# Recommender scoring with gathered embeddings, two cross layers and an MLP

A Trainium2 kernel in raw Bass, and a series of changes to it. Each change is traced through the code, then its result is given.

The kernel scores 2048 user and item pairs in 8 blocks of 256 rows; each block has two units, one gathered from the user table and one from the item table. The tensor engine transposes a unit into PSUM bank `tp[k % 2]`, the scalar engine rounds it to `xT_hi` and later copies it whole to `xT`, and the vector engine writes the remainder `xT_lo`. Layers 1 and 2 multiply split high and low parts, with the layer 1 bias folded through `w2` into `b2_folded`. Dot products with `cw1`, `cw2` and `Wo` give the cross part, and layer 3 adds the deep part. Each engine runs its own instruction stream, and counting semaphores alone order the streams.

## The reference

~~~python
import numpy as np
import jax
import jax.numpy as jnp
def _softmax(x, axis=-1):
    return jax.nn.softmax(x, axis=axis)
def _gelu(x):
    return jax.nn.gelu(x, approximate=True)
def _silu(x):
    return jax.nn.silu(x)
def _sigmoid(x):
    return jax.nn.sigmoid(x)
def _layernorm(x, axis=-1, eps=1e-05):
    m = jnp.mean(x, axis=axis, keepdims=True)
    v = jnp.var(x, axis=axis, keepdims=True)
    return (x - m) / jnp.sqrt(v + eps)
def _scatter_add(tgt, idx, src, axis=0):
    return tgt.at[idx].add(src)
def _segment_sum(src, seg, n):
    return jax.ops.segment_sum(src, seg, n)
kernel_name = 'mk_rec_standalone_d1_rec_r8_6b59be'
def setup_inputs(seed: int=0):
    np.random.seed(seed)
    _w = jnp.asarray
    def _rec_inputs():
        import jax
        import jax.numpy as jnp
        _rk = jax.random.key(seed)
        r_user = jax.random.randint(jax.random.fold_in(_rk, 1), (2048,), 72, 499949, jnp.int32)
        r_item = jax.random.randint(jax.random.fold_in(_rk, 2), (2048,), 13, 99986, jnp.int32)
        return (r_user, r_item)
    r_user, r_item = _rec_inputs()
    def _L0_rec_setup():
        import jax, jax.numpy as jnp
        import numpy as np
        B = 2048
        USER_NUM = 62500
        ITEM_NUM = 12500
        D = 512
        DEEP = [512, 256, 128, 64]
        key = jax.random.key(seed)
        ks = jax.random.split(key, 12)
        s = 0.02
        inp = {'user': jax.random.randint(ks[0], (B,), 0, USER_NUM, dtype=jnp.int64 if jax.config.jax_enable_x64 else jnp.int32), 'item': jax.random.randint(ks[1], (B,), 0, ITEM_NUM, dtype=jnp.int64 if jax.config.jax_enable_x64 else jnp.int32), 'user_emb': jax.random.normal(ks[2], (USER_NUM, D // 2), dtype=jnp.float32) * s, 'item_emb': jax.random.normal(ks[3], (ITEM_NUM, D // 2), dtype=jnp.float32) * s, 'cw1': jax.random.normal(ks[4], (D,), dtype=jnp.float32) * s, 'cw2': jax.random.normal(ks[5], (D,), dtype=jnp.float32) * s, 'dW1': jax.random.normal(ks[6], (DEEP[0], DEEP[1]), dtype=jnp.float32) * s, 'db1': jnp.zeros((DEEP[1],), dtype=jnp.float32), 'dW2': jax.random.normal(ks[7], (DEEP[1], DEEP[2]), dtype=jnp.float32) * s, 'db2': jnp.zeros((DEEP[2],), dtype=jnp.float32), 'dW3': jax.random.normal(ks[8], (DEEP[2], DEEP[3]), dtype=jnp.float32) * s, 'db3': jnp.zeros((DEEP[3],), dtype=jnp.float32), 'Wo': jax.random.normal(ks[9], (D + DEEP[3], 1), dtype=jnp.float32) * s, 'bo': jnp.zeros((1,), dtype=jnp.float32)}
        return inp
    _L0_rec_all = _L0_rec_setup()
    _L0_rec_in = {k: v for k, v in _L0_rec_all.items() if k in ('user_emb', 'item_emb', 'cw1', 'cw2', 'dW1', 'db1', 'dW2', 'db2', 'dW3', 'db3', 'Wo', 'bo')}
    del _L0_rec_all
    return {'r_user': r_user, 'r_item': r_item, 'L0_rec_user_emb': _L0_rec_in['user_emb'], 'L0_rec_item_emb': _L0_rec_in['item_emb'], 'L0_rec_cw1': _L0_rec_in['cw1'], 'L0_rec_cw2': _L0_rec_in['cw2'], 'L0_rec_dW1': _L0_rec_in['dW1'], 'L0_rec_db1': _L0_rec_in['db1'], 'L0_rec_dW2': _L0_rec_in['dW2'], 'L0_rec_db2': _L0_rec_in['db2'], 'L0_rec_dW3': _L0_rec_in['dW3'], 'L0_rec_db3': _L0_rec_in['db3'], 'L0_rec_Wo': _L0_rec_in['Wo'], 'L0_rec_bo': _L0_rec_in['bo']}
def reference(r_user, r_item, L0_rec_user_emb, L0_rec_item_emb, L0_rec_cw1, L0_rec_cw2, L0_rec_dW1, L0_rec_db1, L0_rec_dW2, L0_rec_db2, L0_rec_dW3, L0_rec_db3, L0_rec_Wo, L0_rec_bo):
    import jax
    import jax.numpy as jnp
    def _L0_rec_ref(user, item, user_emb, item_emb, cw1, cw2, dW1, db1, dW2, db2, dW3, db3, Wo, bo):
        import jax, jax.numpy as jnp
        import numpy as np
        B = 2048
        USER_NUM = 62500
        ITEM_NUM = 12500
        D = 512
        DEEP = [512, 256, 128, 64]
        ue = user_emb[user]
        ie = item_emb[item]
        x0 = jnp.concatenate([ue, ie], axis=-1)
        x1 = x0 * (x0 @ cw1)[:, None] + x0
        x2 = x0 * (x1 @ cw2)[:, None] + x1
        h = jax.nn.relu(x0 @ dW1 + db1)
        h = jax.nn.relu(h @ dW2 + db2)
        h = jax.nn.relu(h @ dW3 + db3)
        out = jnp.concatenate([x2, h], axis=-1) @ Wo + bo
        return out.reshape(-1)
    y = _L0_rec_ref(r_user, r_item, L0_rec_user_emb, L0_rec_item_emb, L0_rec_cw1, L0_rec_cw2, L0_rec_dW1, L0_rec_db1, L0_rec_dW2, L0_rec_db2, L0_rec_dW3, L0_rec_db3, L0_rec_Wo, L0_rec_bo)
    return y
_drawn_inputs = setup_inputs
def setup_inputs(seed=0):
    import zlib
    import numpy as np
    out = dict(_drawn_inputs(seed))
    spreads = {'L0_rec_db1': (0.0, 0.1), 'L0_rec_db2': (0.0, 0.1), 'L0_rec_db3': (0.0, 0.1)}
    factors = {'L0_rec_cw1': 27.056, 'L0_rec_cw2': 5.045, 'L0_rec_dW1': 8.0, 'L0_rec_dW2': 8.0}
    for name, (base, spread) in spreads.items():
        noise = np.random.default_rng([zlib.crc32(name.encode()), seed]).standard_normal(out[name].shape)
        drawn = base * np.exp(spread * noise) if base else spread * noise
        out[name] = jnp.asarray(drawn.astype(out[name].dtype))
    for name, factor in factors.items():
        out[name] = (out[name] * factor).astype(out[name].dtype)
    return out
~~~

## The kernel

This version passes the check below.

~~~python
from contextlib import ExitStack
import concourse.bass as bass
from concourse import mybir
P = 128
def recommender(nc, user_ids, item_ids, user_emb, item_emb, cw1, cw2,
                dW1, db1, dW2, db2, dW3, db3, Wo, bo, scores):
    f32, f32r, i32 = mybir.dt.float32, mybir.dt.float32r, mybir.dt.int32
    ALU, ACT = mybir.AluOpType, mybir.ActivationFunctionType
    BATCH = user_ids.shape[0]
    HALF = user_emb.shape[1]
    D = 2 * HALF
    H1, H2, H3 = dW1.shape[1], dW2.shape[1], dW3.shape[1]
    TILES = BATCH // P
    S = 2
    N = S * P
    BLOCKS = TILES // S
    CH = HALF // P
    C1 = D // P
    C2 = H1 // P
    UNITS = 2 * BLOCKS
    TABLES = (user_emb, item_emb)
    DOTS = 3
    WARM_UP = 14
    Q = 32
    with ExitStack() as ctx:
        def sb(name, shape, dt=f32):
            return ctx.enter_context(nc.sbuf_tensor(name, shape, dt))
        def psum(name):
            return ctx.enter_context(nc.psum_tensor(name, [P, 512], f32))
        def sem(name):
            return ctx.enter_context(nc.semaphore(name))
        ids = sb("ids", [P, 2, TILES], i32)
        wrap = sb("wrap", [P, 2, TILES])
        wrapped = sb("wrapped", [P, 2, TILES])
        row_ids = sb("row_ids", [P, 2, TILES], i32)
        x = sb("x", [P, UNITS, S, HALF])
        xT = sb("xT", [P, UNITS, CH, N])
        xT_hi = sb("xT_hi", [P, UNITS, CH, N], f32r)
        xT_lo = sb("xT_lo", [P, UNITS, CH, N], f32r)
        w1 = sb("w1", [P, C1, H1])
        w1_hi = sb("w1_hi", [P, C1, H1], f32r)
        w1_lo = sb("w1_lo", [P, C1, H1], f32r)
        w2 = sb("w2", [P, C2, H2])
        w2_hi = sb("w2_hi", [P, C2, H2], f32r)
        w2_lo = sb("w2_lo", [P, C2, H2], f32r)
        w3 = sb("w3", [P, H3])
        R_DOT, R_B1, R_B2, R_B3, R_WOH = 0, DOTS * C1, DOTS * C1 + C2, DOTS * C1 + C2 + 1, DOTS * C1 + C2 + 2
        ROWS = R_WOH + 1
        vec_rows = sb("vec_rows", [P, P])
        vec = sb("vec", [P, ROWS])
        neg_b1 = sb("neg_b1", [P, C2])
        b2_folded = sb("b2_folded", [P, 1])
        bo_all = sb("bo_all", [P, 1])
        dot_w = sb("dot_w", [P, C1, Q])
        woh = sb("woh", [P, Q])
        ident = sb("ident", [P, P])
        h1_hi = sb("h1_hi", [P, 2, C2, N], f32r)
        h1_lo = sb("h1_lo", [P, 2, C2, N], f32r)
        h2 = sb("h2", [P, 2, N])
        h3 = sb("h3", [P, 2, N])
        dots = sb("dots", [P, 2, P])
        parts = sb("parts", [P, BLOCKS, S, 2, 4])
        both = sb("both", [P, TILES, 4])
        cross2 = sb("cross2", [P, TILES])
        cross = sb("cross", [P, TILES])
        score = sb("score", [P, TILES])
        tp = [psum("tp0"), psum("tp1")]
        h1p = [[psum(f"h1p{buf}{n}") for n in range(C2)] for buf in range(2)]
        h23_bank, dot_bank = psum("h23_bank"), psum("dot_bank")
        h2p, h3p = h23_bank[:, 0:N], h23_bank[:, N:N + P]
        last_part = h23_bank[:, N + P:N + P + S]
        dotp, dotTp = dot_bank[:, 0:P], dot_bank[:, P:2 * P]
        ids_landed = [sem("user_ids_landed"), sem("item_ids_landed")]
        vec_landed, w1_landed = sem("vec_landed"), sem("w1_landed")
        w2_landed, w3_landed, bo_landed = sem("w2_landed"), sem("w3_landed"), sem("bo_landed")
        x_landed = [sem(f"x_landed{k}") for k in range(UNITS)]
        wrap_done, ids_ready = sem("wrap_done"), sem("ids_ready")
        vec_zeroed = sem("vec_zeroed")
        zeroed, ident_zeroed, ident_ready = sem("zeroed"), sem("ident_zeroed"), sem("ident_ready")
        vecT_done, vec_ready, cols_ready = sem("vecT_done"), sem("vec_ready"), sem("cols_ready")
        fold_done, b2_ready = sem("fold_done"), sem("b2_ready")
        w1_hi_ready, w1_lo_ready = sem("w1_hi_ready"), sem("w1_lo_ready")
        w2_hi_ready, w2_lo_ready = sem("w2_hi_ready"), sem("w2_lo_ready")
        xT_done, hi_ready, whole_ready, lo_ready = sem("xT_done"), sem("hi_ready"), sem("whole_ready"), sem("lo_ready")
        h1_done, h1_hi_ready, h1_lo_ready = sem("h1_done"), sem("h1_hi_ready"), sem("h1_lo_ready")
        h2_done, h2_ready, h3_done = sem("h2_done"), sem("h2_ready"), sem("h3_done")
        h3a_ready, h3b_ready = sem("h3a_ready"), sem("h3b_ready")
        dots_done, dots_ready, dotsT_done, parts_ready = sem("dots_done"), sem("dots_ready"), sem("dotsT_done"), sem("parts_ready")
        both_ready, cross2_ready, cross_ready, score_ready = sem("both_ready"), sem("cross2_ready"), sem("cross_ready"), sem("score_ready")
        last_part_done, stored = sem("last_part_done"), sem("stored")
        block = ctx.enter_context(nc.Block())
        @block.sync
        def _(sp):
            sp.dma_start(ids[:, 0, :], user_ids.rearrange("(p t) -> p t", t=TILES)).then_inc(ids_landed[0], 16)
            sp.dma_start(ids[:, 1, :], item_ids.rearrange("(p t) -> p t", t=TILES)).then_inc(ids_landed[1], 16)
            sp.dma_start(w1[:, :, :], dW1.rearrange("(c p) n -> p c n", p=P)).then_inc(w1_landed, 16)
            row = lambda v: v.rearrange("(r n) -> r n", n=P)
            sp.wait_ge(vec_zeroed, 1)
            sp.dma_start(vec_rows[R_B1:R_B2, :], row(db1)).then_inc(vec_landed, 16)
            sp.dma_start(vec_rows[R_B2:R_B3, :], row(db2)).then_inc(vec_landed, 16)
            sp.dma_start(vec_rows[R_DOT:R_DOT + C1, :], row(cw1)).then_inc(vec_landed, 16)
            sp.dma_start(vec_rows[R_DOT + C1:R_DOT + 2 * C1, :], row(cw2)).then_inc(vec_landed, 16)
            sp.dma_start(vec_rows[R_DOT + 2 * C1:R_B1, :], Wo[0:D, :].rearrange("(r n) o -> r (n o)", n=P)).then_inc(vec_landed, 16)
            sp.dma_start(vec_rows[R_B3:R_WOH, :].rearrange("a (r n) -> a r n", n=H3),
                         db3.rearrange("(a r n) -> a r n", a=1, r=1).to_broadcast([1, P // H3, H3])).then_inc(vec_landed, 16)
            sp.dma_start(vec_rows[R_WOH:ROWS, 0:H3], Wo[D:D + H3, :].rearrange("(r n) o -> r (n o)", n=H3)).then_inc(vec_landed, 16)
            sp.dma_start(w2[:, :, :], dW2.rearrange("(c p) n -> p c n", p=P)).then_inc(w2_landed, 16)
            sp.dma_start(w3[:, :], dW3).then_inc(w3_landed, 16)
            sp.dma_start(bo_all[:, :], bo.rearrange("(a n) -> a n", a=1).to_broadcast([P, 1])).then_inc(bo_landed, 16)
            sp.wait_ge(score_ready, 2)
            sp.dma_start(scores.rearrange("(p t) -> p t", t=TILES), score[:, :]).then_inc(stored, 16)
            sp.wait_ge(stored, 16)
        @block.gpsimd
        def _(pool):
            pool.memset(ident[:, :], 0.0).then_inc(ident_zeroed, 1)
            pool.wait_ge(ident_zeroed, 1)
            pool.affine_select(out=ident[:, :], in_=ident[:, :], compare_op=ALU.not_equal, fill=1.0,
                               base=0, pattern=[[-1, P]], channel_multiplier=1).then_inc(ident_ready, 1)
            for k in range(UNITS):
                if k < 2:
                    pool.wait_ge(ids_ready, k + 1)
                for s in range(S):
                    t = (k // 2) * S + s
                    pool.indirect_dma_start(
                        out=x[:, k, s, :], out_offset=None, in_=TABLES[k % 2],
                        in_offset=bass.IndirectOffsetOnAxis(ap=row_ids[:, k % 2, t:t + 1], axis=0),
                    ).then_inc(x_landed[k], 16)
        @block.scalar
        def _(act):
            act.preload_act_table(ACT.Relu)
            act.wait_ge(w1_landed, 16)
            nc.scalar.activation(w1_hi[:, :, :], w1[:, :, :], ACT.Copy).then_inc(w1_hi_ready, 1)
            def hi_of(k):
                act.wait_ge(xT_done, k + 1)
                nc.scalar.activation(xT_hi[:, k, :, :], tp[k % 2][:, :], ACT.Copy).then_inc(hi_ready, 1)
            def whole_of(k):
                act.wait_ge(lo_ready, k + 1)
                nc.scalar.activation(xT[:, k, :, :], tp[k % 2][:, :], ACT.Copy).then_inc(whole_ready, 1)
            def keep_h2(b):
                act.wait_ge(h2_done, b + 1)
                if b == 0:
                    act.wait_ge(b2_ready, 1)
                if b >= 2:
                    act.wait_ge(h3_done, b - 1)
                nc.scalar.activation(h2[:, b % 2, :], h2p[:, 0:N], ACT.Relu, bias=b2_folded[:, 0:1]).then_inc(h2_ready, 1)
            def keep_h3_first(b):
                act.wait_ge(h3_done, b + 1)
                if b == 0:
                    act.wait_ge(zeroed, 4)
                if b >= 2:
                    act.wait_ge(dots_done, b - 1)
                nc.scalar.activation(h3[0:H3, b % 2, 0:P], h3p[0:H3, 0:P], ACT.Relu,
                                     bias=vec[0:H3, R_B3:R_B3 + 1]).then_inc(h3a_ready, 1)
            def keep_dots(b):
                act.wait_ge(dots_done, b + 1)
                if b >= 2:
                    act.wait_ge(dotsT_done, b - 1)
                nc.scalar.activation(dots[:, b % 2, :], dotp[:, 0:P], ACT.Copy).then_inc(dots_ready, 1)
            hi_of(0)
            act.wait_ge(w2_landed, 16)
            nc.scalar.activation(w2_hi[:, :, :], w2[:, :, :], ACT.Copy).then_inc(w2_hi_ready, 1)
            whole_of(0)
            for b in range(BLOCKS):
                if b >= 2:
                    keep_dots(b - 2)
                hi_of(2 * b + 1)
                if b >= 1:
                    keep_h2(b - 1)
                whole_of(2 * b + 1)
                if b + 1 < BLOCKS:
                    hi_of(2 * b + 2)
                if b >= 1:
                    keep_h3_first(b - 1)
                if b + 1 < BLOCKS:
                    whole_of(2 * b + 2)
            keep_dots(BLOCKS - 2)
            keep_dots(BLOCKS - 1)
            keep_h2(BLOCKS - 1)
            keep_h3_first(BLOCKS - 1)
        @block.vector
        def _(dve):
            nc.vector.memset(vec_rows[:, :], 0.0).then_inc(vec_zeroed, 1)
            nc.vector.memset(dot_w[:, :, :], 0.0).then_inc(zeroed, 1)
            nc.vector.memset(woh[:, :], 0.0).then_inc(zeroed, 1)
            for buf in range(2):
                nc.vector.memset(h3[H3:P, buf, :], 0.0).then_inc(zeroed, 1)
            for table in range(2):
                rows = TABLES[table].shape[0]
                dve.wait_ge(ids_landed[table], 16)
                nc.vector.tensor_scalar(wrap[:, table, :], ids[:, table, :], 0.0, float(rows),
                                        ALU.is_lt, ALU.mult).then_inc(wrap_done, 1)
                dve.wait_ge(wrap_done, 2 * table + 1)
                nc.vector.tensor_tensor(wrapped[:, table, :], wrap[:, table, :], ids[:, table, :], ALU.add).then_inc(wrap_done, 1)
                dve.wait_ge(wrap_done, 2 * table + 2)
                nc.vector.tensor_scalar(row_ids[:, table, :], wrapped[:, table, :], 0.0, float(rows - 1),
                                        ALU.max, ALU.min).then_inc(ids_ready, 1)
            def lo_of(k):
                dve.wait_ge(hi_ready, k + 1)
                nc.vector.tensor_tensor(xT_lo[:, k, :, :], tp[k % 2][:, :].rearrange("p (c n) -> p c n", c=CH),
                                        xT_hi[:, k, :, :].bitcast(f32), ALU.subtract).then_inc(lo_ready, 1)
            dve.wait_ge(w1_hi_ready, 1)
            nc.vector.tensor_tensor(w1_lo[:, :, :], w1[:, :, :], w1_hi[:, :, :].bitcast(f32), ALU.subtract).then_inc(w1_lo_ready, 1)
            dve.wait_ge(vecT_done, 1)
            nc.vector.tensor_copy(vec[:, :], h2p[:, 0:ROWS]).then_inc(vec_ready, 1)
            dve.wait_ge(vec_ready, 1)
            dve.wait_ge(zeroed, 4)
            nc.vector.tensor_copy(dot_w[:, :, 0:DOTS],
                                  vec[:, R_DOT:R_B1].rearrange("p (i c) -> p c i", c=C1)).then_inc(cols_ready, 1)
            nc.vector.tensor_copy(woh[:, DOTS:DOTS + 1], vec[:, R_WOH:ROWS]).then_inc(cols_ready, 1)
            nc.vector.tensor_scalar(neg_b1[:, :], vec[:, R_B1:R_B2], -1.0, None, ALU.mult).then_inc(cols_ready, 1)
            dve.wait_ge(cols_ready, 3)
            lo_of(0)
            dve.wait_ge(w2_hi_ready, 1)
            nc.vector.tensor_tensor(w2_lo[:, :, :], w2[:, :, :], w2_hi[:, :, :].bitcast(f32), ALU.subtract).then_inc(w2_lo_ready, 1)
            def keep_h1(b):
                for n in range(C2):
                    if n == C2 - 1 and b == BLOCKS - 1:
                        keep_parts(b - 1)
                    dve.wait_ge(h1_done, C2 * b + n + 1)
                    if b >= 2:
                        dve.wait_ge(h2_done, b - 1)
                    nc.vector.tensor_scalar(h1_hi[:, b % 2, n, :], h1p[b % 2][n][:, 0:N], neg_b1[:, n:n + 1], None,
                                            ALU.max).then_inc(h1_hi_ready, 1)
                    dve.wait_ge(h1_hi_ready, C2 * b + n + 1)
                    nc.vector.scalar_tensor_tensor(h1_lo[:, b % 2, n, :], h1p[b % 2][n][:, 0:N], neg_b1[:, n:n + 1],
                                                   h1_hi[:, b % 2, n, :].bitcast(f32),
                                                   ALU.max, ALU.subtract).then_inc(h1_lo_ready, 1)
            def keep_h3_second(b):
                dve.wait_ge(h3_done, b + 1)
                if b >= 2:
                    dve.wait_ge(dots_done, b - 1)
                nc.vector.tensor_scalar(h3[0:H3, b % 2, P:N], h3p[H3:P, 0:P], vec[H3:P, R_B3:R_B3 + 1], 0.0,
                                        ALU.add, ALU.max).then_inc(h3b_ready, 1)
            def keep_parts(b):
                dve.wait_ge(dotsT_done, b + 1)
                nc.vector.tensor_copy(parts[:, b, :, :, :],
                                      dotTp[:, 0:P].rearrange("p (s h q) -> p s h q", s=S, h=2)[:, :, :, 0:4]).then_inc(parts_ready, 1)
            lo_of(1)
            dve.wait_ge(fold_done, 1)
            nc.vector.tensor_tensor(b2_folded[:, :], h3p[:, 0:1], vec[:, R_B2:R_B3], ALU.add).then_inc(b2_ready, 1)
            for b in range(BLOCKS):
                if b >= 2:
                    keep_parts(b - 2)
                if b >= 1:
                    lo_of(2 * b + 1)
                if b >= 1:
                    keep_h3_second(b - 1)
                if b + 1 < BLOCKS:
                    lo_of(2 * b + 2)
                keep_h1(b)
            keep_parts(BLOCKS - 1)
            dve.wait_ge(parts_ready, BLOCKS)
            of_tile = parts[:, :, :, :, :].rearrange("p b s h i -> p (b s) h i")
            nc.vector.tensor_tensor(both[:, :, :], of_tile[:, :, 0, :], of_tile[:, :, 1, :], ALU.add).then_inc(both_ready, 1)
            dve.wait_ge(both_ready, 1)
            nc.vector.scalar_tensor_tensor(cross2[:, :], both[:, :, 1], 1.0, both[:, :, 2], ALU.add, ALU.mult).then_inc(cross2_ready, 1)
            dve.wait_ge(cross2_ready, 1)
            nc.vector.scalar_tensor_tensor(cross[:, :], both[:, :, 0], 1.0, cross2[:, :], ALU.add, ALU.mult).then_inc(cross_ready, 1)
            dve.wait_ge(cross_ready, 1)
            dve.wait_ge(bo_landed, 16)
            nc.vector.scalar_tensor_tensor(score[:, :], both[:, :, 3], bo_all[:, 0:1], cross[:, :], ALU.add, ALU.add).then_inc(score_ready, 1)
            keep_h3_second(BLOCKS - 1)
            dve.wait_ge(last_part_done, 1)
            dve.wait_ge(score_ready, 1)
            nc.vector.tensor_tensor(score[:, TILES - S:TILES], score[:, TILES - S:TILES], last_part, ALU.add).then_inc(score_ready, 1)
        @block.tensor
        def _(pe):
            mm = nc.tensor.matmul
            def vectors_to_columns():
                pe.wait_ge(vec_landed, 16 * 7)
                nc.tensor.transpose(h2p[:, 0:P], vec_rows[:, :], ident[:, :]).then_inc(vecT_done, 1)
            def fold_b1():
                pe.wait_ge(vec_ready, 1)
                pe.wait_ge(w2_landed, 16)
                for c in range(C2):
                    last = mm(h3p, w2[:, c, :], vec[:, R_B1 + c:R_B1 + c + 1].to_broadcast([P, P]), start=(c == 0), stop=(c == C2 - 1))
                last.then_inc(fold_done, 1)
            def transpose_unit(k):
                pe.wait_ge(x_landed[k], 16 * S)
                if k >= 2:
                    pe.wait_ge(whole_ready, k - 1)
                for s in range(S):
                    for c in range(CH):
                        last = nc.tensor.transpose(tp[k % 2][:, c * N + s * P:c * N + (s + 1) * P],
                                                   x[:, k, s, c * P:(c + 1) * P], ident[:, :])
                last.then_inc(xT_done, 1)
            def layer1_half(b, table):
                k = 2 * b + table
                pe.wait_ge(hi_ready, k + 1)
                for n in range(C2):
                    if table == 1 and n == C2 - 1 and b == BLOCKS - 1:
                        last_dot(b - 1)
                    if table == 0 and b >= 2:
                        pe.wait_ge(h1_lo_ready, C2 * (b - 2) + n + 1)
                    cols = slice(n * P, (n + 1) * P)
                    out = h1p[b % 2][n][:, 0:N]
                    for c in range(CH):
                        wc = table * CH + c
                        mm(out, w1_hi[:, wc, cols], xT_hi[:, k, c, :], start=(wc == 0), stop=False)
                        mm(out, w1_lo[:, wc, cols], xT_hi[:, k, c, :], start=False, stop=False)
                    pe.wait_ge(lo_ready, k + 1)
                    for c in range(CH):
                        wc = table * CH + c
                        last = mm(out, w1_hi[:, wc, cols], xT_lo[:, k, c, :], start=False, stop=(wc == C1 - 1))
                    if table == 1:
                        last.then_inc(h1_done, 1)
            def layer2(b):
                if b == 0:
                    pe.wait_ge(w2_lo_ready, 1)
                    pe.wait_ge(b2_ready, 1)
                else:
                    pe.wait_ge(h3a_ready, b)
                    pe.wait_ge(h3b_ready, b)
                for c in range(C2):
                    pe.wait_ge(h1_hi_ready, C2 * b + c + 1)
                    mm(h2p, w2_hi[:, c, :], h1_hi[:, b % 2, c, :], start=(c == 0), stop=False)
                    mm(h2p, w2_lo[:, c, :], h1_hi[:, b % 2, c, :], start=False, stop=False)
                    pe.wait_ge(h1_lo_ready, C2 * b + c + 1)
                    last = mm(h2p, w2_hi[:, c, :], h1_lo[:, b % 2, c, :], start=False, stop=(c == C2 - 1))
                last.then_inc(h2_done, 1)
            def dot_products(b):
                if b == 0:
                    pe.wait_ge(cols_ready, 3)
                else:
                    pe.wait_ge(parts_ready, b)
                pe.wait_ge(whole_ready, 2 * b + 2)
                for c in range(CH):
                    for s in range(S):
                        for table in range(2):
                            q = Q * (2 * s + table)
                            last = mm(dotp[q:q + Q, 0:P], dot_w[:, table * CH + c, :],
                               xT[:, 2 * b + table, c, s * P:(s + 1) * P],
                               start=(c == 0), stop=(c == CH - 1 and (table == 1 or b == BLOCKS - 1)))
                if b == BLOCKS - 1:
                    last.then_inc(dots_done, 1)
            def layer3(b):
                if b == 0:
                    pe.wait_ge(w3_landed, 16)
                pe.wait_ge(h2_ready, b + 1)
                for s in range(S):
                    last = mm(h3p[s * H3:(s + 1) * H3, 0:P], w3[:, :], h2[:, b % 2, s * P:(s + 1) * P], start=True, stop=True)
                last.then_inc(h3_done, 1)
            def last_dot(b):
                pe.wait_ge(h3a_ready, b + 1)
                pe.wait_ge(h3b_ready, b + 1)
                for s in range(S):
                    q = Q * 2 * s
                    last = mm(dotp[q:q + Q, 0:P], woh[:, :], h3[:, b % 2, s * P:(s + 1) * P], start=False, stop=True)
                last.then_inc(dots_done, 1)
            def dots_to_rows(b):
                pe.wait_ge(dots_ready, b + 1)
                nc.tensor.transpose(dotTp[:, 0:P], dots[:, b % 2, :], ident[:, :]).then_inc(dotsT_done, 1)
            pe.wait_ge(ident_ready, 1)
            def keep_warm(n):
                for _ in range(n):
                    mm(dotp, ident[:, :], ident[:, :], start=True, stop=True)
            keep_warm(WARM_UP)
            vectors_to_columns()
            transpose_unit(0)
            keep_warm(3)
            transpose_unit(1)
            pe.wait_ge(w1_lo_ready, 1)
            for b in range(BLOCKS):
                layer1_half(b, 0)
                if b >= 2:
                    dots_to_rows(b - 2)
                if b == 0:
                    fold_b1()
                else:
                    transpose_unit(2 * b + 1)
                    layer2(b - 1)
                    dot_products(b - 1)
                if b + 1 < BLOCKS:
                    transpose_unit(2 * b + 2)
                if b >= 1:
                    layer3(b - 1)
                layer1_half(b, 1)
                if 1 <= b < BLOCKS - 1:
                    last_dot(b - 1)
            dots_to_rows(BLOCKS - 2)
            dot_products(BLOCKS - 1)
            layer2(BLOCKS - 1)
            dots_to_rows(BLOCKS - 1)
            layer3(BLOCKS - 1)
            pe.wait_ge(h3a_ready, BLOCKS)
            pe.wait_ge(h3b_ready, BLOCKS)
            for s in range(S):
                last = mm(last_part[:, s:s + 1], h3[:, (BLOCKS - 1) % 2, s * P:(s + 1) * P], woh[:, DOTS:DOTS + 1], start=True, stop=True)
            last.then_inc(last_part_done, 1)
INPUTS = ["r_user", "r_item", "L0_rec_user_emb", "L0_rec_item_emb", "L0_rec_cw1", "L0_rec_cw2",
          "L0_rec_dW1", "L0_rec_db1", "L0_rec_dW2", "L0_rec_db2", "L0_rec_dW3", "L0_rec_db3",
          "L0_rec_Wo", "L0_rec_bo"]
def kernel(**inputs):
    import numpy as np
    import concourse.bacc as bacc
    from concourse.bass_utils import run_bass_kernel_spmd
    nc = bacc.Bacc("TRN2", target_bir_lowering=False, num_devices=1)
    arrays = {name: np.ascontiguousarray(inputs[name]) for name in INPUTS}
    args = [nc.dram_tensor(name, a.shape, mybir.dt.from_np(a.dtype), kind="ExternalInput").ap()
            for name, a in arrays.items()]
    batch = arrays["r_user"].shape[0]
    scores = nc.dram_tensor("scores", (batch,), mybir.dt.float32, kind="ExternalOutput").ap()
    recommender(nc, *args, scores)
    ran = run_bass_kernel_spmd(nc, [arrays], core_ids=[0])
    return ran.results[0]["scores"]
~~~

## The check

Each version is built for the chip and then run in the instruction-level simulator with its race detector on. The run must end, and the outputs must be finite and agree with the reference within bounds. A version can fail by a data race (a PSUM bank conflict among them), a semaphore race, a deadlock, NaN or inf, wrong values, a read of memory that it has not written, or a refusal by the build. The simulator fills memory that was never written with NaN and refuses most reads of bytes that still belong to an earlier tile.

## Change 1, to the kernel above

~~~diff
--- before.py
+++ after.py
@@ -287,21 +287,18 @@
             def layer1_half(b, table):
                 k = 2 * b + table
                 pe.wait_ge(hi_ready, k + 1)
+                pe.wait_ge(lo_ready, k + 1)
                 for n in range(C2):
                     if table == 1 and n == C2 - 1 and b == BLOCKS - 1:
                         last_dot(b - 1)
                     if table == 0 and b >= 2:
                         pe.wait_ge(h1_lo_ready, C2 * (b - 2) + n + 1)
                     cols = slice(n * P, (n + 1) * P)
-                    out = h1p[b % 2][n][:, 0:N]
                     for c in range(CH):
                         wc = table * CH + c
-                        mm(out, w1_hi[:, wc, cols], xT_hi[:, k, c, :], start=(wc == 0), stop=False)
-                        mm(out, w1_lo[:, wc, cols], xT_hi[:, k, c, :], start=False, stop=False)
-                    pe.wait_ge(lo_ready, k + 1)
-                    for c in range(CH):
-                        wc = table * CH + c
-                        last = mm(out, w1_hi[:, wc, cols], xT_lo[:, k, c, :], start=False, stop=(wc == C1 - 1))
+                        mm(h1p[b % 2][n][:, 0:N], w1_hi[:, wc, cols], xT_hi[:, k, c, :], start=(wc == 0), stop=False)
+                        mm(h1p[b % 2][n][:, 0:N], w1_hi[:, wc, cols], xT_lo[:, k, c, :], start=False, stop=False)
+                        last = mm(h1p[b % 2][n][:, 0:N], w1_lo[:, wc, cols], xT_hi[:, k, c, :], start=False, stop=(wc == C1 - 1))
                     if table == 1:
                         last.then_inc(h1_done, 1)
             def layer2(b):
~~~

The change moves layer1_half's wait on lo_ready ahead of its column loop and issues each chunk's three matmuls together, with the w1_lo product last. Two things are to be checked: whether lo_of(k) can reach its increment of lo_ready without needing any matmul now queued behind that wait, and whether each h1p group still has one start matmul first and its last product before h1_done.

`lo_of(k)` waits for `hi_ready` at k + 1, raised by `hi_of(k)` after unit k is transposed. Units 0 and 1 are transposed before the block loop, unit 2b + 1 earlier in trip b, and unit 2b + 2 in trip b, one trip before `layer1_half(b + 1, 0)`. Ahead of these `lo_of` calls the vector engine holds `keep_parts(b - 2)`, `keep_h1(b - 1)` and `keep_h3_second(b - 1)`. They need `dots_to_rows(b - 2)`, `layer1_half(b - 1, 1)` and `layer3(b - 1)`. The scalar engine's `keep_dots(b - 2)` and `keep_h2(b - 1)` need `last_dot(b - 2)` and `layer2(b - 1)`. All of that is issued before the wait in question, so no circle forms.

Each `h1p[b % 2][n]` is a bank of its own, and its group has 4 chunks times 3 products, 12 matmuls. `start=(wc == 0)` holds only for the first. The twelfth is the `w1_lo` product at `wc` = 3, and it carries `h1_done`. The Trainium skill's page "TensorE: Matmul & The Clock Gate" states that matmuls complete in program order, so `h1_done` covers all 12.

Verdict: it passes the check.

Result: the version passed the check.

## Change 2, on top of change 1

~~~diff
--- before.py
+++ after.py
@@ -235,9 +235,6 @@
                 dve.wait_ge(dotsT_done, b + 1)
                 nc.vector.tensor_copy(parts[:, b, :, :, :],
                                       dotTp[:, 0:P].rearrange("p (s h q) -> p s h q", s=S, h=2)[:, :, :, 0:4]).then_inc(parts_ready, 1)
-            lo_of(1)
-            dve.wait_ge(fold_done, 1)
-            nc.vector.tensor_tensor(b2_folded[:, :], h3p[:, 0:1], vec[:, R_B2:R_B3], ALU.add).then_inc(b2_ready, 1)
             for b in range(BLOCKS):
                 if b >= 2:
                     keep_parts(b - 2)
@@ -287,7 +284,6 @@
             def layer1_half(b, table):
                 k = 2 * b + table
                 pe.wait_ge(hi_ready, k + 1)
-                pe.wait_ge(lo_ready, k + 1)
                 for n in range(C2):
                     if table == 1 and n == C2 - 1 and b == BLOCKS - 1:
                         last_dot(b - 1)
~~~

The change deletes the vector engine's lo_of(1) call, its fold_done wait and its b2_folded add, and deletes the lo_ready wait in layer1_half. Two things are to be checked: whether every xT_lo unit is written and ordered before the matmuls that read it, and whether b2_folded is written and b2_ready reaches 1 for the waits in keep_h2 and layer2.

The vector engine's remaining calls are `lo_of(0)`, then `lo_of(2 * b + 1)` under `if b >= 1:`, then `lo_of(2 * b + 2)`. They write units 0, 2, 3, 4 and so on, and unit 1 of `xT_lo` is written by nobody. `layer1_half(0, 1)` has k = 1 and multiplies by `xT_lo[:, k, c, :]`. Its one remaining gate is `hi_ready` at 2. The scalar engine reaches that: `whole_of(0)` needs `lo_ready` at 1, which `lo_of(0)` gives, and `hi_of(1)` follows. On the tensor engine `fold_b1()` and `transpose_unit(2)` also have what they wait for. The matmul therefore reads bytes that were never written. Unit 0 is at fault too, since nothing orders `lo_of(0)` before its reader: timing may leave those bytes filled, but the read is then a data race; unit 1 is empty at any timing.

The deleted add was also the only increment of `b2_ready`, so `layer2(0)` and `keep_h2(0)` could never pass. `layer2(0)` stands in trip 1 of the tensor engine, behind `layer1_half(0, 1)` in trip 0, so the unwritten read comes first.

Verdict: it reads memory that it has not written, or goes out of bounds.

Result: the version read memory that it had not written, or went out of bounds.

~~~text
RuntimeError: Attempt to read data for sbuf tensor xT_lo (id: 13) accessed memory that's uninitialized
~~~

## Change 3, on top of change 1

~~~diff
--- before.py
+++ after.py
@@ -212,6 +212,8 @@
             lo_of(0)
             dve.wait_ge(w2_hi_ready, 1)
             nc.vector.tensor_tensor(w2_lo[:, :, :], w2[:, :, :], w2_hi[:, :, :].bitcast(f32), ALU.subtract).then_inc(w2_lo_ready, 1)
+            dve.wait_ge(fold_done, 1)
+            nc.vector.tensor_tensor(b2_folded[:, :], h3p[:, 0:1], vec[:, R_B2:R_B3], ALU.add).then_inc(b2_ready, 1)
             def keep_h1(b):
                 for n in range(C2):
                     if n == C2 - 1 and b == BLOCKS - 1:
@@ -235,14 +237,10 @@
                 dve.wait_ge(dotsT_done, b + 1)
                 nc.vector.tensor_copy(parts[:, b, :, :, :],
                                       dotTp[:, 0:P].rearrange("p (s h q) -> p s h q", s=S, h=2)[:, :, :, 0:4]).then_inc(parts_ready, 1)
-            lo_of(1)
-            dve.wait_ge(fold_done, 1)
-            nc.vector.tensor_tensor(b2_folded[:, :], h3p[:, 0:1], vec[:, R_B2:R_B3], ALU.add).then_inc(b2_ready, 1)
             for b in range(BLOCKS):
                 if b >= 2:
                     keep_parts(b - 2)
-                if b >= 1:
-                    lo_of(2 * b + 1)
+                lo_of(2 * b + 1)
                 if b >= 1:
                     keep_h3_second(b - 1)
                 if b + 1 < BLOCKS:
@@ -309,11 +307,10 @@
                     pe.wait_ge(h3a_ready, b)
                     pe.wait_ge(h3b_ready, b)
                 for c in range(C2):
-                    pe.wait_ge(h1_hi_ready, C2 * b + c + 1)
-                    mm(h2p, w2_hi[:, c, :], h1_hi[:, b % 2, c, :], start=(c == 0), stop=False)
-                    mm(h2p, w2_lo[:, c, :], h1_hi[:, b % 2, c, :], start=False, stop=False)
                     pe.wait_ge(h1_lo_ready, C2 * b + c + 1)
-                    last = mm(h2p, w2_hi[:, c, :], h1_lo[:, b % 2, c, :], start=False, stop=(c == C2 - 1))
+                    mm(h2p[:, 0:N], w2_hi[:, c, :], h1_hi[:, b % 2, c, :], start=(c == 0), stop=False)
+                    mm(h2p[:, 0:N], w2_hi[:, c, :], h1_lo[:, b % 2, c, :], start=False, stop=False)
+                    last = mm(h2p[:, 0:N], w2_lo[:, c, :], h1_hi[:, b % 2, c, :], start=False, stop=(c == C2 - 1))
                 last.then_inc(h2_done, 1)
             def dot_products(b):
                 if b == 0:
~~~

The change computes b2_folded before the block loop's first lo_of, calls lo_of(1) inside the loop, and makes layer2 wait only on h1_lo_ready with its products reordered. Two things are to be checked: whether the tensor engine can reach fold_done without lo_of(1) having run, and whether h1_lo_ready at a given count also covers the h1_hi chunk that layer2 reads.

`fold_b1()` follows `layer1_half(0, 0)` on the tensor engine. That half waits for `hi_ready` and `lo_ready` at 1, and `lo_of(0)` stands before the moved `dve.wait_ge(fold_done, 1)`. `fold_b1()` adds waits on `vec_ready` and `w2_landed`, both met without unit 1, and so `fold_done` arrives. The vector engine then runs `lo_of(1)` in trip 0. `hi_of(1)` has read `tp[1]` before it, by `hi_ready` at 2, and `whole_of(1)` reads after it, by `lo_ready` at 2. `layer1_half(0, 1)` waits for that same count and stands behind `fold_b1()`, so nothing `lo_of(1)` needs is queued behind it.

In `keep_h1` the write of `h1_hi` raises `h1_hi_ready`, and `dve.wait_ge(h1_hi_ready, C2 * b + n + 1)` holds the `h1_lo` instruction until that count. `h1_lo_ready` at 2b + c + 1 therefore implies that both chunks are complete. The six products still start once, at c = 0, and the sixth carries `h2_done`, for which `keep_h1` waits before reusing the buffers.

Verdict: it passes the check.

Result: the version passed the check.

## Change 4, to the kernel above

~~~diff
--- before.py
+++ after.py
@@ -312,11 +312,10 @@
                     pe.wait_ge(h3a_ready, b)
                     pe.wait_ge(h3b_ready, b)
                 for c in range(C2):
-                    pe.wait_ge(h1_hi_ready, C2 * b + c + 1)
-                    mm(h2p, w2_hi[:, c, :], h1_hi[:, b % 2, c, :], start=(c == 0), stop=False)
-                    mm(h2p, w2_lo[:, c, :], h1_hi[:, b % 2, c, :], start=False, stop=False)
                     pe.wait_ge(h1_lo_ready, C2 * b + c + 1)
-                    last = mm(h2p, w2_hi[:, c, :], h1_lo[:, b % 2, c, :], start=False, stop=(c == C2 - 1))
+                    mm(h2p[:, 0:N], w2_hi[:, c, :], h1_hi[:, b % 2, c, :], start=(c == 0), stop=False)
+                    mm(h2p[:, 0:N], w2_hi[:, c, :], h1_lo[:, b % 2, c, :], start=False, stop=False)
+                    last = mm(h2p[:, 0:N], w2_lo[:, c, :], h1_hi[:, b % 2, c, :], start=False, stop=(c == C2 - 1))
                 last.then_inc(h2_done, 1)
             def dot_products(b):
                 if b == 0:
~~~

The change makes layer2 wait only on h1_lo_ready for each chunk and issues the w2_lo product last, writing h2p as an explicit slice. Two things are to be checked: whether h1_lo_ready at a given count also orders the write of the h1_hi chunk that layer2 reads, and whether the h2p accumulation still opens once and ends with the matmul that increments h2_done.

For each n, `keep_h1` writes `h1_hi[:, b % 2, n, :]` and raises `h1_hi_ready`. It then executes `dve.wait_ge(h1_hi_ready, C2 * b + n + 1)` before the instruction that writes `h1_lo` and raises `h1_lo_ready`. That second instruction even takes `h1_hi` as an input. `h1_lo_ready` at 2b + c + 1 can thus be reached only after the high chunk of the same index is complete, and one wait covers all three products of chunk c.

A block issues 2 chunks times 3 products into `h2p[:, 0:N]`, which is the same 256 columns as `h2p`. `start=(c == 0)` sits on the first of the six alone. The sixth is the `w2_lo` product at c = 1, and `last.then_inc(h2_done, 1)` attaches to it; by the program-order completion the Trainium skill's page "TensorE: Matmul & The Clock Gate" states, all six are done by then. The start clears bits across `h23_bank`, yet `h3a_ready` and `h3b_ready` at b show that block b - 1's `h3p` was already read. The sum is whole when `keep_h2` reads it.

Verdict: it passes the check.

Result: the version passed the check.
